# Replacing the two-block layout and its mid-kernel barrier with one block and semaphore hand-overs between the MLP and causal phases

A Trainium2 kernel in raw Bass, reviewed for correctness before it was run.

## The reference

~~~python
import numpy as np
import jax
import jax.numpy as jnp
def _softmax(x, axis=-1):
    return jax.nn.softmax(x, axis=axis)
def _gelu(x):
    return jax.nn.gelu(x, approximate=True)
def _silu(x):
    return jax.nn.silu(x)
def _sigmoid(x):
    return jax.nn.sigmoid(x)
def _layernorm(x, axis=-1, eps=1e-05):
    m = jnp.mean(x, axis=axis, keepdims=True)
    v = jnp.var(x, axis=axis, keepdims=True)
    return (x - m) / jnp.sqrt(v + eps)
def _scatter_add(tgt, idx, src, axis=0):
    return tgt.at[idx].add(src)
def _segment_sum(src, seg, n):
    return jax.ops.segment_sum(src, seg, n)
kernel_name = 'mk_xattn_seq_d2_seqx_r2_98df86'
def setup_inputs(seed: int=0):
    np.random.seed(seed)
    _w = jnp.asarray
    def _rec_inputs():
        import jax
        import jax.numpy as jnp
        _rk = jax.random.key(seed)
        x = -0.0002928 + 1 * jax.random.normal(jax.random.fold_in(_rk, 1), (16, 256, 512), jnp.float32)
        _lenS = 256 - jax.random.randint(jax.random.fold_in(_rk, 7), (16,), 0, max(1, 256 // 4) + 1, jnp.int32)
        _lenS2 = 256 - jax.random.randint(jax.random.fold_in(_rk, 8), (16,), 0, max(1, 256 // 4) + 1, jnp.int32)
        _ctx_1024P = jax.random.normal(jax.random.fold_in(_rk, 11), (16, 16, 512), jnp.float32)
        _ctx_1024c = jax.random.dirichlet(jax.random.fold_in(_rk, 511), 0.3 * jnp.ones((16,), jnp.float32), (16, 256))
        _ctx_1024t = jnp.einsum('bsk,bkd->bsd', _ctx_1024c, _ctx_1024P)
        _ctx_1024t = _ctx_1024t * jax.lax.rsqrt(jnp.mean(jnp.square(_ctx_1024t)) + 1e-12) * 0.953939
        ctx_1024 = -1.39393e-06 + 0.999914 * (_ctx_1024t + 0.3 * jax.random.normal(jax.random.fold_in(_rk, 611), (16, 256, 512), jnp.float32))
        _validS = jnp.arange(256)[None, :] < _lenS[:, None]
        _validS2 = jnp.arange(256)[None, :] < _lenS2[:, None]
        _causal = jnp.tril(jnp.ones((256, 256), dtype=bool))
        mask_BxSxS2_bk0 = jnp.logical_not(jnp.broadcast_to(_validS2[:, None, :], (16, 256, 256)))
        return (x, ctx_1024, mask_BxSxS2_bk0)
    x, ctx_1024, mask_BxSxS2_bk0 = _rec_inputs()
    def _L0_xattn_setup():
        import jax, jax.numpy as jnp
        import numpy as np
        EPS = 1e-05
        def layer_norm(x, w, b):
            mu = jnp.mean(x, axis=-1, keepdims=True)
            var = jnp.var(x, axis=-1, keepdims=True)
            return (x - mu) * jax.lax.rsqrt(var + EPS) * w + b
        key = jax.random.key(seed)
        ks = jax.random.split(key, 12)
        B, N, M, C = (2, 1024, 1024, 512)
        H = 16
        hid = 4 * C
        s = lambda d: 1.0 / np.sqrt(d)
        return {'x': jax.random.normal(ks[0], (B, N, C), jnp.float32), 'context': jax.random.normal(ks[1], (B, M, C), jnp.float32), 'xa_mask': jax.random.bernoulli(ks[2], 0.1, (B, N, M)), 'qn_w': jnp.ones((C,), jnp.float32), 'qn_b': jnp.zeros((C,), jnp.float32), 'cn_w': jnp.ones((C,), jnp.float32), 'cn_b': jnp.zeros((C,), jnp.float32), 'n2_w': jnp.ones((C,), jnp.float32), 'n2_b': jnp.zeros((C,), jnp.float32), 'q_w': jax.random.normal(ks[3], (C, C), jnp.float32) * s(C), 'kv_w': jax.random.normal(ks[4], (C, 2 * C), jnp.float32) * s(C), 'proj_w': jax.random.normal(ks[5], (C, C), jnp.float32) * s(C), 'proj_b': jnp.zeros((C,), jnp.float32), 'fc1_w': jax.random.normal(ks[6], (C, hid), jnp.float32) * s(C), 'fc1_b': jnp.zeros((hid,), jnp.float32), 'fc2_w': jax.random.normal(ks[7], (hid, C), jnp.float32) * s(hid), 'fc2_b': jnp.zeros((C,), jnp.float32)}
    _L0_xattn_all = _L0_xattn_setup()
    _L0_xattn_in = {k: v for k, v in _L0_xattn_all.items() if k in ('qn_w', 'qn_b', 'cn_w', 'cn_b', 'n2_w', 'n2_b', 'q_w', 'kv_w', 'proj_w', 'proj_b', 'fc1_w', 'fc1_b', 'fc2_w', 'fc2_b')}
    del _L0_xattn_all
    def _L1_xattn_setup():
        import jax, jax.numpy as jnp
        import numpy as np
        EPS = 1e-05
        def _layernorm(x, g, b):
            m = jnp.mean(x, axis=-1, keepdims=True)
            v = jnp.mean((x - m) ** 2, axis=-1, keepdims=True)
            return (x - m) / jnp.sqrt(v + EPS) * g + b
        def _mha(x, kv, Wq, Wk, Wv, mask, causal):
            m = mask[:, None]
            Q = jnp.einsum('bsd,hdk->bhsk', x, Wq) * m
            K = jnp.einsum('bsd,hdk->bhsk', kv, Wk) * m
            V = jnp.einsum('bsd,hdk->bhsk', kv, Wv) * m
            energy = jnp.einsum('bhsk,bhtk->bhst', Q, K)
            S = energy.shape[-1]
            lengths = jnp.sum(energy[:, :, 0, :] != 0, axis=-1)
            cols = jnp.arange(S)
            energy = jnp.where(cols[None, None, None, :] >= lengths[:, :, None, None], -jnp.inf, energy)
            if causal:
                energy = jnp.where(cols[None, :] > cols[:, None], -jnp.inf, energy)
            dk = Wq.shape[-1]
            score = jax.nn.softmax(energy / jnp.sqrt(jnp.asarray(dk, energy.dtype)), axis=-1)
            out = jnp.einsum('bhst,bhtk->bhsk', score, V) * m
            B, H, Sx, dkk = out.shape
            return out.transpose(0, 2, 1, 3).reshape(B, Sx, H * dkk)
        key = jax.random.key(seed)
        ks = jax.random.split(key, 20)
        B, S, D, H = (2, 1024, 512, 16)
        dk = D // H
        sd = 0.02
        inp = {'x': jax.random.normal(ks[0], (B, S, D), jnp.float32), 'context': jax.random.normal(ks[1], (B, S, D), jnp.float32), 'Wq1': jax.random.normal(ks[2], (H, D, dk), jnp.float32) * sd, 'Wk1': jax.random.normal(ks[3], (H, D, dk), jnp.float32) * sd, 'Wv1': jax.random.normal(ks[4], (H, D, dk), jnp.float32) * sd, 'Wq2': jax.random.normal(ks[5], (H, D, dk), jnp.float32) * sd, 'Wk2': jax.random.normal(ks[6], (H, D, dk), jnp.float32) * sd, 'Wv2': jax.random.normal(ks[7], (H, D, dk), jnp.float32) * sd, 'ln1_g': jnp.ones((D,), jnp.float32), 'ln1_b': jnp.zeros((D,), jnp.float32), 'ln2_g': jnp.ones((D,), jnp.float32), 'ln2_b': jnp.zeros((D,), jnp.float32), 'ln3_g': jnp.ones((D,), jnp.float32), 'ln3_b': jnp.zeros((D,), jnp.float32), 'fc1_w': jax.random.normal(ks[8], (D, D), jnp.float32) * sd, 'fc1_b': jnp.zeros((D,), jnp.float32), 'fc2_w': jax.random.normal(ks[9], (D, D), jnp.float32) * sd, 'fc2_b': jnp.zeros((D,), jnp.float32)}
        return inp
    _L1_xattn_all = _L1_xattn_setup()
    _L1_xattn_in = {k: v for k, v in _L1_xattn_all.items() if k in ('Wq1', 'Wk1', 'Wv1', 'Wq2', 'Wk2', 'Wv2', 'ln1_g', 'ln1_b', 'ln2_g', 'ln2_b', 'ln3_g', 'ln3_b', 'fc1_w', 'fc1_b', 'fc2_w', 'fc2_b')}
    del _L1_xattn_all
    return {'x': x, 'ctx_1024': ctx_1024, 'mask_BxSxS2_bk0': mask_BxSxS2_bk0, 'L0_xattn_qn_w': _L0_xattn_in['qn_w'], 'L0_xattn_qn_b': _L0_xattn_in['qn_b'], 'L0_xattn_cn_w': _L0_xattn_in['cn_w'], 'L0_xattn_cn_b': _L0_xattn_in['cn_b'], 'L0_xattn_n2_w': _L0_xattn_in['n2_w'], 'L0_xattn_n2_b': _L0_xattn_in['n2_b'], 'L0_xattn_q_w': _L0_xattn_in['q_w'], 'L0_xattn_kv_w': _L0_xattn_in['kv_w'], 'L0_xattn_proj_w': _L0_xattn_in['proj_w'], 'L0_xattn_proj_b': _L0_xattn_in['proj_b'], 'L0_xattn_fc1_w': _L0_xattn_in['fc1_w'], 'L0_xattn_fc1_b': _L0_xattn_in['fc1_b'], 'L0_xattn_fc2_w': _L0_xattn_in['fc2_w'], 'L0_xattn_fc2_b': _L0_xattn_in['fc2_b'], 'L1_xattn_Wq1': _L1_xattn_in['Wq1'], 'L1_xattn_Wk1': _L1_xattn_in['Wk1'], 'L1_xattn_Wv1': _L1_xattn_in['Wv1'], 'L1_xattn_Wq2': _L1_xattn_in['Wq2'], 'L1_xattn_Wk2': _L1_xattn_in['Wk2'], 'L1_xattn_Wv2': _L1_xattn_in['Wv2'], 'L1_xattn_ln1_g': _L1_xattn_in['ln1_g'], 'L1_xattn_ln1_b': _L1_xattn_in['ln1_b'], 'L1_xattn_ln2_g': _L1_xattn_in['ln2_g'], 'L1_xattn_ln2_b': _L1_xattn_in['ln2_b'], 'L1_xattn_ln3_g': _L1_xattn_in['ln3_g'], 'L1_xattn_ln3_b': _L1_xattn_in['ln3_b'], 'L1_xattn_fc1_w': _L1_xattn_in['fc1_w'], 'L1_xattn_fc1_b': _L1_xattn_in['fc1_b'], 'L1_xattn_fc2_w': _L1_xattn_in['fc2_w'], 'L1_xattn_fc2_b': _L1_xattn_in['fc2_b']}
def reference(x, ctx_1024, mask_BxSxS2_bk0, L0_xattn_qn_w, L0_xattn_qn_b, L0_xattn_cn_w, L0_xattn_cn_b, L0_xattn_n2_w, L0_xattn_n2_b, L0_xattn_q_w, L0_xattn_kv_w, L0_xattn_proj_w, L0_xattn_proj_b, L0_xattn_fc1_w, L0_xattn_fc1_b, L0_xattn_fc2_w, L0_xattn_fc2_b, L1_xattn_Wq1, L1_xattn_Wk1, L1_xattn_Wv1, L1_xattn_Wq2, L1_xattn_Wk2, L1_xattn_Wv2, L1_xattn_ln1_g, L1_xattn_ln1_b, L1_xattn_ln2_g, L1_xattn_ln2_b, L1_xattn_ln3_g, L1_xattn_ln3_b, L1_xattn_fc1_w, L1_xattn_fc1_b, L1_xattn_fc2_w, L1_xattn_fc2_b):
    import jax
    import jax.numpy as jnp
    def _L0_xattn_ref(x, context, xa_mask, qn_w, qn_b, cn_w, cn_b, n2_w, n2_b, q_w, kv_w, proj_w, proj_b, fc1_w, fc1_b, fc2_w, fc2_b):
        import jax, jax.numpy as jnp
        import numpy as np
        EPS = 1e-05
        def layer_norm(x, w, b):
            mu = jnp.mean(x, axis=-1, keepdims=True)
            var = jnp.var(x, axis=-1, keepdims=True)
            return (x - mu) * jax.lax.rsqrt(var + EPS) * w + b
        B, N, C = x.shape
        M = context.shape[1]
        H = 16
        D = C // H
        scale = D ** (-0.5)
        xq = layer_norm(x, qn_w, qn_b)
        ctx = layer_norm(context, cn_w, cn_b)
        q = (xq @ q_w).reshape(B, N, H, D)
        kv = (ctx @ kv_w).reshape(B, M, 2, H, D)
        k, v = (kv[:, :, 0], kv[:, :, 1])
        attn = jnp.einsum('bnhd,bmhd->bhnm', q, k) * scale
        neg = -jnp.finfo(attn.dtype).max
        attn = jnp.where(xa_mask[:, None, :, :], neg, attn)
        attn = jax.nn.softmax(attn, axis=-1)
        out = jnp.einsum('bhnm,bmhd->bnhd', attn, v).reshape(B, N, C)
        out = out @ proj_w + proj_b
        x = x + out
        h = layer_norm(x, n2_w, n2_b)
        h = jax.nn.gelu(h @ fc1_w + fc1_b, approximate=False) @ fc2_w + fc2_b
        return x + h
    def _L1_xattn_ref(x, context, Wq1, Wk1, Wv1, Wq2, Wk2, Wv2, ln1_g, ln1_b, ln2_g, ln2_b, ln3_g, ln3_b, fc1_w, fc1_b, fc2_w, fc2_b):
        import jax, jax.numpy as jnp
        import numpy as np
        EPS = 1e-05
        def _layernorm(x, g, b):
            m = jnp.mean(x, axis=-1, keepdims=True)
            v = jnp.mean((x - m) ** 2, axis=-1, keepdims=True)
            return (x - m) / jnp.sqrt(v + EPS) * g + b
        def _mha(x, kv, Wq, Wk, Wv, mask, causal):
            m = mask[:, None]
            Q = jnp.einsum('bsd,hdk->bhsk', x, Wq) * m
            K = jnp.einsum('bsd,hdk->bhsk', kv, Wk) * m
            V = jnp.einsum('bsd,hdk->bhsk', kv, Wv) * m
            energy = jnp.einsum('bhsk,bhtk->bhst', Q, K)
            S = energy.shape[-1]
            lengths = jnp.sum(energy[:, :, 0, :] != 0, axis=-1)
            cols = jnp.arange(S)
            energy = jnp.where(cols[None, None, None, :] >= lengths[:, :, None, None], -jnp.inf, energy)
            if causal:
                energy = jnp.where(cols[None, :] > cols[:, None], -jnp.inf, energy)
            dk = Wq.shape[-1]
            score = jax.nn.softmax(energy / jnp.sqrt(jnp.asarray(dk, energy.dtype)), axis=-1)
            out = jnp.einsum('bhst,bhtk->bhsk', score, V) * m
            B, H, Sx, dkk = out.shape
            return out.transpose(0, 2, 1, 3).reshape(B, Sx, H * dkk)
        mask0 = 1.0 - jnp.all(x == 0, axis=2, keepdims=True).astype(x.dtype)
        z = _mha(x, x, Wq1, Wk1, Wv1, mask0, causal=True)
        x1 = _layernorm(x + z, ln1_g, ln1_b)
        mask1 = 1.0 - jnp.all(x1 == 0, axis=2, keepdims=True).astype(x1.dtype)
        z = _mha(x1, context, Wq2, Wk2, Wv2, mask1, causal=False)
        x2 = _layernorm(x1 + z, ln2_g, ln2_b)
        z = jnp.maximum(x2 @ fc1_w.T + fc1_b, 0.0) * mask0
        z = (z @ fc2_w.T + fc2_b) * mask0
        return _layernorm(x2 + z, ln3_g, ln3_b)
    x = _L0_xattn_ref(x, ctx_1024, mask_BxSxS2_bk0, L0_xattn_qn_w, L0_xattn_qn_b, L0_xattn_cn_w, L0_xattn_cn_b, L0_xattn_n2_w, L0_xattn_n2_b, L0_xattn_q_w, L0_xattn_kv_w, L0_xattn_proj_w, L0_xattn_proj_b, L0_xattn_fc1_w, L0_xattn_fc1_b, L0_xattn_fc2_w, L0_xattn_fc2_b)
    x = _L1_xattn_ref(x, ctx_1024, L1_xattn_Wq1, L1_xattn_Wk1, L1_xattn_Wv1, L1_xattn_Wq2, L1_xattn_Wk2, L1_xattn_Wv2, L1_xattn_ln1_g, L1_xattn_ln1_b, L1_xattn_ln2_g, L1_xattn_ln2_b, L1_xattn_ln3_g, L1_xattn_ln3_b, L1_xattn_fc1_w, L1_xattn_fc1_b, L1_xattn_fc2_w, L1_xattn_fc2_b)
    return x
_drawn_inputs = setup_inputs
def setup_inputs(seed=0):
    import zlib
    import numpy as np
    out = dict(_drawn_inputs(seed))
    spreads = {'L0_xattn_qn_w': (1.0, 0.2),
     'L0_xattn_qn_b': (0.0, 0.458),
     'L0_xattn_cn_w': (1.0, 0.2),
     'L0_xattn_cn_b': (0.0, 0.1),
     'L0_xattn_n2_w': (1.0, 0.2),
     'L0_xattn_n2_b': (0.0, 0.1),
     'L0_xattn_proj_b': (0.0, 0.1),
     'L0_xattn_fc1_b': (0.0, 0.1),
     'L0_xattn_fc2_b': (0.0, 0.1),
     'L1_xattn_ln1_g': (1.0, 0.2),
     'L1_xattn_ln1_b': (0.0, 0.1),
     'L1_xattn_ln2_g': (1.0, 0.2),
     'L1_xattn_ln2_b': (0.0, 0.1),
     'L1_xattn_ln3_g': (1.0, 0.2),
     'L1_xattn_ln3_b': (0.0, 0.1),
     'L1_xattn_fc1_b': (0.0, 0.1),
     'L1_xattn_fc2_b': (0.0, 0.1)}
    factors = {'L1_xattn_Wq1': 3.451, 'L1_xattn_Wk1': 3.424, 'L1_xattn_Wq2': 3.525, 'L1_xattn_Wk2': 3.55}
    for name, (base, spread) in spreads.items():
        noise = np.random.default_rng([zlib.crc32(name.encode()), seed]).standard_normal(out[name].shape)
        drawn = base * np.exp(spread * noise) if base else spread * noise
        out[name] = jnp.asarray(drawn.astype(out[name].dtype))
    for name, factor in factors.items():
        out[name] = (out[name] * factor).astype(out[name].dtype)
    return out
~~~

## The kernel before

This version passed the check below.

Parts that the change does not touch are left out, as marked.

~~~python
import math
from contextlib import ExitStack
import numpy as np
import concourse.bass as bass
from concourse import mybir
F32 = mybir.dt.float32
F32R = mybir.dt.float32r
BF16 = mybir.dt.bfloat16
I32 = mybir.dt.int32
U8 = mybir.dt.uint8
ALU = mybir.AluOpType
ACT = mybir.ActivationFunctionType
AX_X = mybir.AxisListType.X
P = 128
B, S, C = 16, 256, 512
H = 16
DH = C // H
KC = C // P
HC = P // DH
TT = S // P
HID = 4 * C
EPS = 1e-5
SCALE = float(DH) ** -0.5
F32_MAX = float(np.finfo(np.float32).max)
CUT = 2.0 ** 127
TRI = 1e38
UNITS = KC * TT * 2
IT = 16
QUAD = 32
QUADS = P // QUAD
MLP_NT = 4
MLP_TURNS = B * S // (MLP_NT * P)
class Chain:
    def __init__(self, eng, sem, head, per):
        self.eng, self.sem, self.head, self.per = eng, sem, head, per
        self.base, self.k, self.entered = 0, 0, False
    def turn(self, b):
        want = self.per if self.entered else self.head
        assert self.k == want, (self.sem, "steps", self.k, "of", want)
        self.entered = True
        self.base, self.k = self.head + (b - 1) * self.per, 0
    def done(self, ins):
        ins.then_inc(self.sem, 1)
        self.k += 1
    def wait(self):
        self.eng.wait_ge(self.sem, self.base + self.k)
    def hold(self, s):
        hold(self.eng, self.sem, self.base + self.k, s)
def rows(m):
    return m.rearrange("(k p) n -> p k n", p=P)
# ... lines 51 to 54 left out
def tokens(t, b):
    return t[bass.ds(b, 1)].rearrange("o (t p) c -> p (o t) c", p=P)
def hold(eng, sem, value, s):
    eng.wait_ge(sem, value)
    eng.sem_inc(s["held"], 1)
class Signals(dict):
    def __init__(self, nc, phase):
        super().__init__()
        self.nc, self.phase = nc, phase
    def __missing__(self, name):
        self[name] = self.nc.alloc_semaphore(f"{self.phase}_{name}")
        return self[name]
    def clear(self):
        self.nc.clear_and_free_semaphores(list(self.values()))
BASE = 16512
KB = 1024
SLOT = 16 * KB
REST = 8 * SLOT
ROOM_END = 212832
SIZE = {F32: 4, F32R: 4, I32: 4, U8: 1}
# ... lines 75 to 83 left out
class Common:
    def __init__(self, nc):
# ... lines 86 to 92 left out
        self.keep = r("rows_that_count", [P, B * TT])
        self.largest = r("rows_largest", [P, B * TT])
        self.s = Signals(nc, "all")
def banks(nc, kind, names):
    with ExitStack() as ctx:
        return [ctx.enter_context(nc.psum_tensor(f"{kind}_{name}", [P, 512], F32)) for name in names]
OPENING, OPENED, ROOM = "opening", "opened", "room"
# ... lines 100 to 106 left out
PASSES = ((0, 0), (0, 1), (1, 0))
# ... lines 108 to 114 left out
def attention_phase(nc, kind, x_src, ctx_src, mask_src, dst, mats, vecs, common, last):
    masked_ctx, causal, cross = kind == "mask", kind == "causal", kind == "cross"
    lengths = not masked_ctx
    two = not causal
    NP = 4 if two else 2
    NM = len(mats)
    by_quads = causal
    LOADS = IT * QUADS
    normed_at = [nc.dram_tensor(f"mask_normed_{n}", [B, S, C], F32).ap() for n in ("rows", "context")
# ... lines 124 to 134 left out
    SLOTS = {"mask": (0, 1, 2, 3), "causal": (2, 0, 4), "cross": (5, 6, 7, 0, 2)}[kind]
    W = [room(SLOT * i, SLOT)(f"w{m}", [P, 2, KC, C], F32R) for m, i in enumerate(SLOTS)]
    if masked_ctx:
# ... lines 138 to 141 left out
        QK = rest("qk_parts", [P, 2, 4, S], F32R)
# ... lines 143 to 148 left out
        V = r("v", [P, TT, H, DH])
# ... lines 150 to 155 left out
        OT = r("ot", [P, S])
# ... lines 157 to 171 left out
    else:
# ... lines 173 to 179 left out
        QK = r("qk_parts", [P, 2, 4, S], F32R)
        V = r("v", [P, TT, H, DH])
        OT = r("ot", [P, S])
# ... lines 183 to 239 left out
    SC = [where[f"SC{i}"] for i in range(HC)]
    PT, O, W0, W1 = where["PT"], where["O"], where["W0"], where["W1"]
    HALF = C // 2
    T_BANK = (W1, O) if causal else (SC[2], SC[3], SC[2], SC[3])
# ... lines 244 to 253 left out
    QK_BANK = W1 if cross else W0
    V_BANK = W0 if cross else W1
    POST_BANK = (W1, O) if cross else (SC[2], O)
    PT_BANK = (SC[0], SC[1], PT, PT)
    END_BANK = (W0, PT, SC[2], SC[3])
# ... lines 259 to 271 left out
    NV = len(where_vecs()) + (2 if cross else 0)
    WIDTH = (P, S) if causal else (S, S)
    FROM = (0, P) if causal else (0, S)
    def sync(sp):
# ... lines 276 to 313 left out
        def load_vecs():
            for to, frm in where_vecs():
                sp.dma_start(to, frm, allow_slow_non_contiguous=masked_ctx).then_inc(s["vec_loaded"], IT)
            if cross:
                for i in range(2):
                    sp.dma_start(gb_col[:, i, :], vecs[i].rearrange("(k p) -> p k", p=P),
                                 allow_slow_non_contiguous=True).then_inc(s["vec_loaded"], IT)
        if masked_ctx:
            load_rows(0, first=True)
            load_vecs()
            load_matrix(0)
            load_matrix(1)
            load_mask(0, first=True)
            load_matrix(2)
            sp.dma_start(p_bias[:], vecs[4].partition_broadcast(P)).then_inc(s["bias_loaded"], IT)
            load_matrix(3)
            yield OPENED
        if causal:
            sp.wait_ge(last["t_lo"], KC * MLP_TURNS)
            load_rows(0, first=True)
            load_matrix(0)
            load_matrix(1)
            sp.wait_ge(last["x_biased"], MLP_NT * MLP_TURNS)
            sp.wait_ge(last["xn_ready"], MLP_NT * MLP_TURNS)
            load_matrix(2)
            sp.wait_ge(last["f2_step"], (HID // P - 1) * (MLP_TURNS - 1) + 4)
            load_vecs()
            yield OPENED
            sp.wait_ge(common.s["mlp_stored"], IT * MLP_TURNS)
        if cross:
            sp.wait_ge(last["w_lo_done"], 3 * KC)
            sp.wait_ge(last["last_seen"], 1)
            for i in range(3):
                load_matrix(i)
            yield OPENING
            load_matrix(3)
            load_matrix(4)
            sp.wait_ge(last["t_ps"], 2 * B)
            sp.wait_ge(last["x_seen"], B)
            load_rows(0, first=True)
            yield OPENING
            sp.wait_ge(last["v_ps"], 2 * B)
            load_vecs()
            yield OPENING
            load_rows(1)
            yield OPENED
            sp.wait_ge(common.s["causal_stored"], IT * B + 1)
            sp.sem_inc(common.s["past_causal"], 1)
        else:
            load_rows(1)
        def turn(b, prev=True, nxt=True, after=True, late=True):
            ending = cross and not nxt
            if ending and b == B - 1:
                sp.wait_ge(s["t_ps"], NP * B)
                sp.wait_ge(s["x_seen"], B)
                sp.dma_start(x_in[:], tokens(x_src, B - 1)).then_inc(s["last_loaded"], IT)
            if prev and not (ending and b == B):
                if masked_ctx:
                    hold(sp, stored, IT * (b - 1) + 1, s)
                else:
                    hold(sp, s["res_free"], b, s)
                sp.dma_start(res[:], tokens(x_src, b - 1)).then_inc(s["res_loaded"], IT)
# ... lines 376 to 386 left out
            if not cross and prev:
                store(b - 1)
        sp.sem_inc(stored, 1)
        sp.sem_inc(s["res_free"], 1)
        if causal:
            yield ROOM
        yield from turn(0, prev=False, late=False)
        yield from turn(1, late=False)
        with sp.Fori(2, B - 2) as b:
            yield from turn(b)
        yield from turn(B - 2, after=False)
# ... lines 398 to 402 left out
        if cross:
            for t in range(TT):
                sp.wait_ge(s["tail_ready"], t + 1)
                sp.dma_start(tokens(dst, B - 1)[:, t], c_in[:, t]).then_inc(stored, IT)
            sp.sem_inc(common.s["past_cross"], 1)
            sp.wait_ge(stored, IT * (B + 1) + 1)
    def gpsimd(pool):
# ... lines 410 to 429 left out
        if causal:
            pool.wait_ge(last["f2_step"], (HID // P - 1) * (MLP_TURNS - 1) + 4)
            pool.memset(tri[:], 0.0).then_inc(s["tri_chain"], 1)
            pool.wait_ge(s["tri_chain"], 1)
# ... lines 434 to 494 left out
        def last_norm(b):
# ... lines 496 to 504 left out
            if causal:
                pool.sem_inc(s["res_free"], 1)
        def last_gain(b):
            gain, shift = (g3, b3) if cross else (g_rep, b_rep)
# ... lines 509 to 514 left out
            pool.wait_ge(s["out_ready"], b)
        def turn(b, prev=True, cur=True, nxt=True):
            if masked_ctx:
                if nxt:
# ... lines 519 to 591 left out
            pool.wait_ge(s["rstd_ready"], 1)
            for t in range(TT):
                pool.tensor_scalar(c_in[:, t], c_in[:, t], minus_mean[:, TT + t:TT + t + 1],
                                   rstd[:, TT + t:TT + t + 1], ALU.add, ALU.mult).then_inc(s["x_ready"], 2)
            constants()
            yield OPENED
        if causal:
            yield OPENING
            query0(0, 0)
            yield OPENED
        if cross:
            masked_context(0)
            yield OPENING
            query0(0, 0)
            yield OPENING
            query0(0, 1)
            yield OPENING
            masked_context(1)
            query0(0, 2)
            yield OPENING
            query0(0, 3)
            yield OPENED
        pool.wait_ge(s["vec_loaded"], IT * NV)
        if masked_ctx:
            pool.wait_ge(s["bias_loaded"], IT)
        yield from turn(0, prev=False)
        with pool.Fori(1, B - 1) as b:
            yield from turn(b)
        if cross:
            pool.wait_ge(common.s["past_causal"], 4)
            last.clear()
        yield from turn(B - 1, nxt=False)
        yield from turn(B, cur=False, nxt=False)
        if cross:
            pool.wait_ge(common.s["past_cross"], 4)
            s.clear()
    def scalar(act):
        def matrix_hi(i, quarters=range(KC)):
            act.wait_ge(s[f"stage_loaded{i}"], IT)
            for k in quarters:
                act.activation(W[i][:, 0, k], raw[i][:, k], ACT.Copy, scale=-SCALE if i == 0 else 1.0
                               ).then_inc(s["w_hi_done"], 1)
        def turned(b, k):
            act.wait_ge(s["t_ps"], NP * b + k + 1)
            if masked_ctx:
                at = 2 * (k // 2)
                for i in range(2):
                    ch = 2 * (k % 2) + i
                    ins = act.activation(t32[k // 2][:, k % 2, i, :], turned_rows(b, k)[:, i], ACT.Identity,
                                         scale=wcol[:, at, ch:ch + 1], bias=wcol[:, at + 1, ch:ch + 1])
                ins.then_inc(s["t_act"], 1)
                return
            if causal and k == 1 and (not isinstance(b, int) or b > 0):
                act.wait_ge(s["v_ps"], 2 * b)
            to = (xT if k < 2 else cT)[0][:, 2 * (k % 2):2 * (k % 2) + 2, :]
            act.activation(to, turned_rows(b, k), ACT.Copy).then_inc(s["t_hi"], 1)
        def qk(b, c):
            n = KC * b + c + 1
# ... lines 650 to 654 left out
            G = QK_BANK
# ... lines 656 to 680 left out
        def attended(b, c):
            n = KC * b + c + 1
            act.wait_ge(s["av_done"], n)
            if lengths:
                act.wait_ge(s["nan_done"], n)
                ins = act.activation(OT[:], O[:, 0:S], ACT.Identity, bias=nan0[:, c % KC:c % KC + 1])
# ... lines 687 to 992 left out
            turned(0, 0)
            turned(0, 1)
            yield OPENING
            matrix_hi(1)
            yield OPENING
            matrix_hi(2)
            yield OPENING
            qk(0, 0)
            values(0, 0)
            qk(0, 1)
            yield OPENED
        if cross:
            for i in range(3):
                for k in range(KC):
                    matrix_hi(i, (k,))
                    yield OPENING
            for k in range(4):
                turned(0, k)
                yield OPENING
            qk(0, 0)
            yield OPENING
            qk(0, 1)
            yield OPENING
            for u in (0, 1, 2):
                exps(0, u)
            yield OPENED
            act.wait_ge(s["vec_loaded"], IT * NV)
        yield from turn(0, False, True, True)
        if cross:
            act.wait_ge(common.s["causal_stored"], IT * B + 1)
            act.sem_inc(common.s["past_causal"], 1)
            act.wait_ge(s["w_lo_done"], NM * KC)
        with act.Fori(1, B - 1) as b:
            yield from turn(b, True, True, True)
        yield from turn(B - 1, True, True, False)
        yield from turn(B, True, False, False)
        if cross:
            act.sem_inc(common.s["past_cross"], 1)
    def vector(dve):
        head = {"mask": 8, "causal": 13, "cross": 14}[kind]
        per = {"mask": 6, "causal": 17, "cross": 23}[kind]
        chain = Chain(dve, s["chain"], head, per)
        def matrix_lo(i, quarters=range(KC)):
            for k in quarters:
                dve.wait_ge(s["w_hi_done"], KC * i + k + 1)
                dve.scalar_tensor_tensor(out=W[i][:, 1, k], in0=raw[i][:, k], scalar=-SCALE if i == 0 else 1.0,
                                         in1=W[i][:, 0, k].bitcast(F32), op0=ALU.mult, op1=ALU.subtract
                                         ).then_inc(s["w_lo_done"], 1)
        def turn_over(b, k):
            if masked_ctx:
                if k % 2 == 0:
                    dve.wait_ge(s[f"quads_loaded{k // 2}"], LOADS * b)
                dve.wait_ge(s["t_lo"], NP * (b - 1) + k + 1)
                dve.transpose(turned_rows(b, k).rearrange("p c (a j) -> p c a j", j=QUAD),
                              quads[k // 2][:].rearrange("p a (i c) -> p c a i", c=KC)[:, 2 * (k % 2):2 * (k % 2) + 2]
                              ).then_inc(s["t_ps"], 1)
                return
            if k == 0:
                dve.wait_ge(s["x_loaded"], LOADS * (b + 1))
            if isinstance(b, int) and b == 0:
                dve.wait_ge(last["t_act"], KC * MLP_TURNS)
            elif not isinstance(b, int) or b > 1:
                dve.wait_ge(s["t_lo"], NP * (b - 1) + k + 1)
# ... lines 1056 to 1058 left out
        def front(b):
# ... lines 1060 to 1087 left out
            else:
                chain.done(dve.tensor_reduce(big[:], x_in[:], AX_X, ALU.max, apply_absolute_value=True))
        def rows_seen(b):
            chain.wait()
            largest = common.largest[:, bass.ds(b * TT, TT)] if causal else big[:]
            dve.tensor_scalar(m_next[:], largest, 0.0, None, ALU.not_equal).then_inc(s["x_seen"], 1)
        def turned(b, k):
            dst_t = (xT if k < 2 else cT)
# ... lines 1096 to 1107 left out
        def qk_lo(b, c):
            r = c % 2
            G = QK_BANK
# ... lines 1111 to 1133 left out
        def masks_and_minima(b, u):
# ... lines 1135 to 1139 left out
            if cross:
                dve.wait_ge(s["s_ready"], KC * b + c + 1)
                ins = dve.tensor_reduce(low[:, u % 4, :], SC[h][:].rearrange("p (t k) -> p t k", t=TT), AX_X,
                                        ALU.min)
            else:
# ... lines 1145 to 1210 left out
        def project(b, t):
# ... lines 1212 to 1215 left out
            if t == 1:
                dve.wait_ge(s["proj_read"], TT * b + 1)
                dve.sem_inc(s["out_ready"], 1)
        def hidden_parts(b, p):
            sl = slice(2 * p, 2 * p + 2)
# ... lines 1221 to 1225 left out
        def fed(b, t):
# ... lines 1227 to 1236 left out
            if t == TT - 1:
                chain.hold(s)
                dve.sem_inc(s["res_free"], 1)
        def rows_kept(b):
            chain.done(dve.tensor_copy(m_cur[:], m_next[:]))
            if causal:
                chain.done(dve.tensor_copy(keep[:, bass.ds(b * TT, TT)], m_next[:]))
            chain.hold(s)
        def mask_turn(b, prev, cur, nxt, after=True):
            if cur and prev:
                minima(b, 0)
# ... lines 1248 to 1301 left out
                    turned(b + 1, k)
            if prev:
                project(b, 1)
            normed(b, 2)
            over_sums(b, 3)
            if nxt:
                qk_lo(b + 1, 0)
                mask_floats(b + 1)
            else:
                yield ROOM
                yield ROOM
            if nxt and after:
                front(b + 2)
            elif nxt:
                yield ROOM
                dve.sem_inc(s["chain"], 2)
                chain.k += 2
        def causal_turn(b, prev, cur, nxt):
            first = not prev
            if cur:
                minima(b, 0)
            if nxt:
                turn_over(b + 1, 0)
                turn_over(b + 1, 1)
            if not nxt:
                yield ROOM
            if cur:
                cuts(b, 1)
            else:
                yield ROOM
            if prev:
                attended(b, -1)
            if cur:
                rows_kept(b)
                qk_lo(b, 2)
            if not nxt:
                yield ROOM
            if prev:
                add_z(b)
            if cur:
                minima(b, 1)
            else:
                yield ROOM
            if first:
                yield ROOM
                yield ROOM
                yield ROOM
            if prev:
                row_stats()
                ln_var(b, 0)
            if cur:
                cuts(b, 2)
                attended(b, 0)
                qk_lo(b, 3)
            if nxt:
                turned(b + 1, 0)
                turned(b + 1, 1)
# ... lines 1359 to 1493 left out
        def cross_end(b):
# ... lines 1495 to 1541 left out
            for t in range(TT):
                dve.wait_ge(s["tail_rstd"], t + 1)
                dve.scalar_tensor_tensor(out=c_in[:, t], in0=c_in[:, t], scalar=rstd[1][:, t:t + 1], in1=b3[:],
                                         op0=ALU.mult, op1=ALU.add).then_inc(s["tail_ready"], 1)
        def turn(b, prev=True, cur=True, nxt=True, after=True):
            if prev and cur:
                chain.turn(b)
# ... lines 1549 to 1552 left out
            else:
                yield from mask_turn(b, prev, cur, nxt, after) if masked_ctx else causal_turn(b, prev, cur, nxt)
        dve.sem_inc(s["z_done"], 1)
        dve.sem_inc(s["proj_read"], 1)
        if masked_ctx:
            front(0)
# ... lines 1559 to 1562 left out
            turned(0, 2)
            turned(0, 3)
            matrix_lo(2)
            mask_floats(0)
            qk_lo(0, 0)
            minima(0, 0)
            front(1)
            qk_lo(0, 1)
            yield OPENED
        if causal:
            dve.wait_ge(last["y_seen"], 1)
            rows_seen(0)
            turn_over(0, 0)
            turn_over(0, 1)
            yield OPENING
            matrix_lo(0)
            yield OPENING
            turned(0, 0)
            turned(0, 1)
            yield OPENING
            matrix_lo(1)
            yield OPENING
            matrix_lo(2)
            yield OPENING
            qk_lo(0, 0)
            cuts(0, 0)
            qk_lo(0, 1)
            yield OPENED
            dve.tensor_reduce(common.largest[:, (MLP_TURNS - 1) * MLP_NT:], common.mlp_rows[:], AX_X, ALU.max,
                              apply_absolute_value=True).then_inc(s["last_seen"], 1)
            dve.wait_ge(s["last_seen"], 1)
            dve.wait_ge(s["tri_done"], 2)
        if cross:
            for i in range(3):
                for k in range(KC):
                    matrix_lo(i, (k,))
                    yield OPENING
            front(0)
            yield OPENING
            rows_seen(0)
            yield OPENING
            turned(0, 0)
            turned(0, 1)
            yield OPENING
            turned(0, 2)
            yield OPENING
            turned(0, 3)
            yield OPENING
            qk_lo(0, 0)
            yield OPENING
            cuts(0, 0)
            yield OPENING
            qk_lo(0, 1)
            yield OPENING
            minima(0, 0)
            yield OPENING
            cuts(0, 1)
            qk_lo(0, 2)
            yield OPENING
            front(1)
            rows_kept(0)
            rows_seen(1)
            yield OPENING
            minima(0, 1)
            yield OPENED
        dve.wait_ge(s["vec_loaded"], IT * NV)
        yield from turn(0, prev=False)
        if cross:
            dve.wait_ge(common.s["causal_stored"], IT * B + 1)
            dve.sem_inc(common.s["past_causal"], 1)
        with dve.Fori(1, B - 2 if masked_ctx else B - 1) as b:
            yield from turn(b)
        if masked_ctx:
            yield from turn(B - 2, after=False)
        yield from turn(B - 1, nxt=False)
        yield from turn(B, cur=False, nxt=False)
        if cross:
            dve.sem_inc(common.s["past_cross"], 1)
    def tensor(pe):
        def turn_over(b, k):
            src = x_in if k < 2 else c_in
            if k % 2 == 0:
                if masked_ctx and k == 0 and isinstance(b, int) and b == 0:
                    pe.wait_ge(s["first_ready"], TT)
                elif masked_ctx:
                    pe.wait_ge(s["x_ready"], 4 * b + k + 2)
                elif k == 0:
                    pe.wait_ge(s["x_loaded"], IT * (b + 1))
                else:
                    pe.wait_ge(s["c_masked"], TT * (b + 1))
            for i in range(2):
                ch = 2 * (k % 2) + i
                for t in range(TT):
                    tile = (src[:, t].rearrange("p (f k) -> p k f", k=KC)[:, ch] if spread(0)
                            else src[:, t, ch * P:(ch + 1) * P])
                    ins = pe.transpose(t_bank(b, k)[:, i * S + t * P:i * S + (t + 1) * P], tile, ident[:])
# ... lines 1659 to 1686 left out
        def scores(b, c):
            n = KC * b + c + 1
            r = c % 2
            pe.wait_ge(s["qk_lo"], n)
            if lengths:
                pe.wait_ge(s["cut_ready"], n)
            if c > 0 or not isinstance(b, int) or b > 0:
                pe.wait_ge(s["exp_done"], UNITS * b + HC * c)
                pe.wait_ge(s["copied"], UNITS * b + HC * c - 2)
            for qt in range(TT):
                at = slice(FROM[qt], FROM[qt] + WIDTH[qt])
                for m, (a, p) in enumerate(PASSES):
                    for h in range(HC):
                        own = slice(h * DH, (h + 1) * DH)
                        ins = pe.matmul(SC[h][:, at], QK[own, r, 1 - a, qt * P:(qt + 1) * P],
                                        QK[own, r, 2 + p, 0:WIDTH[qt]], start=(m == 0),
                                        stop=(masked_ctx and m == 2))
                if lengths:
                    for h in range(HC):
                        own = slice(h * DH, (h + 1) * DH)
                        ins = pe.matmul(SC[h][:, at], ones[own, :], cut[own, r, 0:WIDTH[qt]],
                                        start=False, stop=True)
            ins.then_inc(s["s_ready"], 1)
        def turn_probs(b, u):
# ... lines 1711 to 2208 left out
        if causal:
            yield OPENING
            pe.wait_ge(last["gelu"], HID // P * MLP_TURNS)
            first_queries()
            first_keys()
# ... lines 2214 to 2239 left out
            yield OPENING
            pe.wait_ge(s["qk_lo"], 1)
            queries(0, 1)
            yield OPENING
            pe.wait_ge(last["copied"], UNITS * (B - 1) + 12)
            energies0(0, 0)
            keys(0, 1, 0)
            yield OPENING
            keys(0, 1, 1)
            pe.wait_ge(s["len_ready"], 1)
            yield OPENING
            pe.wait_ge(last["exp_done"], UNITS * B)
            pe.wait_ge(last["copied"], UNITS * B - 2)
            scores(0, 0)
            yield OPENING
            pe.wait_ge(s["qk_lo"], 2)
            queries(0, 2)
            yield OPENING
            keys(0, 2)
            turn_probs(0, 0)
            pe.wait_ge(last["copied"], UNITS * B)
            energies0(0, 1)
            pe.wait_ge(s["w_lo_done"], 3 * KC)
            values(0, 0, 0)
            turn_probs(0, 1)
            yield OPENED
        pe.wait_ge(s["w_lo_done"], 3 * KC)
        yield from turn(0, False, True, True)
        if cross:
            pe.sem_inc(common.s["past_causal"], 1)
        pe.wait_ge(s["w_lo_done"], NM * KC)
        with pe.Fori(1, B - 1) as b:
            yield from turn(b, True, True, True)
        yield from turn(B - 1, True, True, False)
        yield from turn(B, True, False, False)
        if cross:
            pe.sem_inc(common.s["past_cross"], 1)
    return s, (sync, gpsimd, scalar, vector, tensor)
def mlp_phase(nc, x_src, dst, normed, w1, w2, n_w, n_b, b1, b2, common, last):
    NT, TURNS = MLP_NT, MLP_TURNS
    N = NT * P
    MH = HID // P
    x_t = x_src.rearrange("b s c -> (b s) c").rearrange("(n t p) c -> n p t c", t=NT, p=P)
    d_t = dst.rearrange("b s c -> (b s) c").rearrange("(n t p) c -> n p t c", t=NT, p=P)
    n_t = normed.rearrange("b s c -> (b s) c").rearrange("(n t p) c -> n p t c", t=NT, p=P)
    n_q = normed.rearrange("b s c -> (b s) c").rearrange("(n r) c -> n r c", r=N)
    r = Room(nc, "mlp", REST, 75 * KB)
    xn = r("xn", [P, NT, C])
    xT = [r(f"xT_{part}", [P, KC, N], F32R) for part in ("hi", "lo")]
    hT = [r(f"hT_{part}", [P, 2, N], F32R) for part in ("hi", "lo")]
    xT32 = r("xT", [P, 2, N])
    x = r("x", [P, NT, C])
    stage = r("stage", [P, 2, 4, 512])
    y = common.mlp_rows = r("y", [P, NT, C])
    h32 = r("h32", [P, 2, N])
    b2r = r("b2r", [P, C])
    ncol = r("ncol", [P, 2, KC])
# ... lines 2297 to 2304 left out
    ACC = ACC[2:] + ACC[:2]
# ... lines 2306 to 2311 left out
    VECS = 2 * QUADS + 2
    by_quad = stage[:, 0].rearrange("p k n -> p (k n)").rearrange("p (a f) -> p a f", f=P)
    W = [Room(nc, "mlp", SLOT * i, SLOT)(f"w{n}", [P, 2, 4, 512], F32R) for n, i in enumerate((2, 1, 0, 3, 4, 5, 6, 7))]
    def part_of(w, i):
        return W[i][:, w]
    def sync(sp):
# ... lines 2318 to 2332 left out
        for i, v in enumerate((n_w, n_b)):
            for q in range(QUADS):
                sp.dma_start(ncol[q * QUAD:(q + 1) * QUAD, i, :],
                             v.rearrange("(i k) q -> i k q", i=QUAD)[:, :, q:q + 1].rearrange("i k o -> i (k o)"),
                             allow_slow_non_contiguous=True).then_inc(s["vec_loaded"], IT)
        for to, frm in ((b1col[:], b1), (b2r[:], b2.partition_broadcast(P))):
            sp.dma_start(to, frm).then_inc(s["vec_loaded"], IT)
# ... lines 2340 to 2347 left out
        sp.wait_ge(common.s["mask_stored"], IT * B + 1)
        sp.sem_inc(common.s["past_mask"], 1)
        def turn(b, last=False):
            if not last:
# ... lines 2352 to 2358 left out
            hold(sp, s["out_ready"], b + 1, s)
            sp.dma_start(d_t[bass.ds(b, 1)].rearrange("o p t c -> p (o t) c"), y[:]).then_inc(stored, IT)
        turn(0)
        with sp.Fori(1, TURNS - 1) as b:
            turn(b)
        yield ROOM
        turn(TURNS - 1, last=True)
    def gpsimd(pool):
        def power(b):
            pool.wait_ge(s["var_ready"], b + 1)
            pool.tensor_tensor(rstd[:], rstd[:], common.half[:], ALU.pow).then_inc(s["rstd_ready"], 1)
        def residual(b, first=False):
            if not first:
                pool.wait_ge(stored, IT * b)
                pool.wait_ge(s["y_seen"], b)
            for t in range(NT):
                pool.tensor_tensor(y[:, t], x[:, t], b2r[:], ALU.add).then_inc(s["x_biased"], 1)
        power(0)
        yield OPENING
        pool.wait_ge(s["vec_loaded"], VECS * IT)
        pool.wait_ge(s["w_lo"], 8)
        residual(0, first=True)
        yield OPENED
        with pool.Fori(0, TURNS - 1) as b:
            power(b + 1)
            residual(b + 1)
        pool.wait_ge(common.s["past_mask"], 4)
        last.clear()
        yield ROOM
    def scalar(act):
        def matrix_hi(i, quarters=range(4)):
            act.wait_ge(s[f"stage_loaded{i % 2}"], IT * (i // 2 + 1))
            for k in quarters:
                act.activation(part_of(0, i)[:, k, :], stage[:, i % 2, k, :], ACT.Copy).then_inc(s["w_hi"], 1)
        def turned(b, k):
            act.wait_ge(s["t_ps"], KC * b + k + 1)
            if k >= 2:
                act.wait_ge(s["t_lo"], KC * b + k - 1)
            act.activation(xT32[:, k % 2, :], TB[k % 2][:], ACT.Identity, scale=ncol[:, 0, k:k + 1],
                           bias=ncol[:, 1, k:k + 1]).then_inc(s["t_act"], 1)
        def gelu(b, m):
            act.wait_ge(s["f1_ps"], MH * b + m + 1)
            act.activation(h32[:, m % 2, :], F1[m % 2][:], ACT.Gelu, bias=b1col[:, m:m + 1]).then_inc(s["gelu"], 1)
        matrix_hi(0, (0,))
        yield OPENING
        act.wait_ge(s["vec_loaded"], VECS * IT)
        turned(0, 0)
        turned(0, 1)
        yield OPENING
        matrix_hi(0, (1,))
        yield OPENING
        matrix_hi(0, (2, 3))
        yield OPENING
        turned(0, 2)
        turned(0, 3)
        yield OPENING
        matrix_hi(1, (0,))
# ... lines 2416 to 2424 left out
        for m in range(1, MH):
# ... lines 2426 to 2434 left out
            if m < 7:
                matrix_hi(m + 1, (2, 3) if m == 1 else range(4))
        act.sem_inc(common.s["past_mask"], 1)
        turned(1, 2)
        turned(1, 3)
        with act.Fori(1, TURNS - 1) as b:
            for m in range(MH):
                if m == MH - 1:
# ... lines 2443 to 2451 left out
    def vector(dve):
        dve.sem_inc(s["acc_read"], 1)
        def norm(b):
            dve.wait_ge(s["x_loaded"], IT * (b + 1))
# ... lines 2456 to 2499 left out
        def finish(b):
# ... lines 2501 to 2505 left out
            dve.wait_ge(s["acc_read"], NT * (b + 1) + 1)
            dve.sem_inc(s["out_ready"], 1)
        def rows_seen(b):
            dve.tensor_reduce(common.largest[:, bass.ds(b * NT, NT)], y[:], AX_X, ALU.max, apply_absolute_value=True
                              ).then_inc(s["y_seen"], 1)
        norm(0)
# ... lines 2512 to 2534 left out
        def turn(b, first=False):
# ... lines 2536 to 2553 left out
            finish(b)
        turn(0, first=True)
        dve.sem_inc(common.s["past_mask"], 1)
        with dve.Fori(1, TURNS - 1) as b:
            turn(b)
        for m in range(MH):
# ... lines 2560 to 2565 left out
    def tensor(pe):
# ... lines 2567 to 2626 left out
        pe.wait_ge(last["qk_lo"], KC * B)
        hidden(0, 0, first=True)
        yield OPENING
        pe.wait_ge(last["proj_read"], TT * (B - 1) + 1)
        hidden(0, 1, first=True)
        yield OPENED
        yield from turn(0, first=True)
        pe.sem_inc(common.s["past_mask"], 1)
        with pe.Fori(1, TURNS - 1) as b:
            yield from turn(b)
        yield from turn(TURNS - 1, last=True)
    return s, (sync, gpsimd, scalar, vector, tensor)
def two_layers(nc, a, out):
    x1 = nc.dram_tensor("after_attention0", [B, S, C], F32).ap()
    x2 = nc.dram_tensor("after_layer0", [B, S, C], F32).ap()
    x3 = nc.dram_tensor("after_attention1", [B, S, C], F32).ap()
    kv = a["L0_xattn_kv_w"]
    common = Common(nc)
    phases = [attention_phase(nc, "mask", a["x"], a["ctx_1024"], a["mask_BxSxS2_bk0"], x1,
                              [a["L0_xattn_q_w"], kv[:, 0:C], kv[:, C:2 * C], a["L0_xattn_proj_w"]],
                              [a["L0_xattn_qn_w"], a["L0_xattn_qn_b"], a["L0_xattn_cn_w"], a["L0_xattn_cn_b"],
                               a["L0_xattn_proj_b"]], common, None)]
    normed = nc.dram_tensor("normed_rows", [B, S, C], F32).ap()
    phases.append(mlp_phase(nc, x1, x2, normed, a["L0_xattn_fc1_w"], a["L0_xattn_fc2_w"], a["L0_xattn_n2_w"],
                            a["L0_xattn_n2_b"], a["L0_xattn_fc1_b"], a["L0_xattn_fc2_b"], common, phases[0][0]))
    phases.append(attention_phase(nc, "causal", x2, None, None, x3,
                                  [a["L1_xattn_Wq1"], a["L1_xattn_Wk1"], a["L1_xattn_Wv1"]],
                                  [a["L1_xattn_ln1_g"], a["L1_xattn_ln1_b"]], common, phases[1][0]))
    phases.append(attention_phase(nc, "cross", x3, a["ctx_1024"], None, out,
                                  [a["L1_xattn_Wq2"], a["L1_xattn_Wk2"], a["L1_xattn_Wv2"], a["L1_xattn_fc1_w"],
                                   a["L1_xattn_fc2_w"]],
                                  [a["L1_xattn_ln2_g"], a["L1_xattn_ln2_b"], a["L1_xattn_fc1_b"], a["L1_xattn_fc2_b"],
                                   a["L1_xattn_ln3_g"], a["L1_xattn_ln3_b"]], common, phases[2][0]))
    engines = (nc.sync, nc.gpsimd, nc.scalar, nc.vector, nc.tensor)
    programs = [[program(eng) for program, eng in zip(phase[1], engines)] for phase in phases] + [[None] * 5]
    def run(pair, e):
        for n in pair:
            side_by_side(programs[n][e], programs[n + 1][e])
    for pair in ((0, 1), (2, 3)):
        with nc.Block() as block:
            @block.sync
            def _(sp):
                run(pair, 0)
            @block.scalar
            def _(act):
                run(pair, 2)
            @block.vector
            def _(dve):
                run(pair, 3)
            @block.tensor
            def _(pe):
                run(pair, 4)
            @block.gpsimd
            def _(pool):
                run(pair, 1)
        if pair[0] == 0:
            phases[1][0].clear()
            nc.all_engine_barrier()
    common.s.clear()
    nc.all_engine_barrier()
COLUMNS = ("L0_xattn_qn_w", "L0_xattn_qn_b", "L0_xattn_cn_w", "L0_xattn_cn_b", "L0_xattn_n2_w", "L0_xattn_n2_b",
           "L0_xattn_fc1_b", "L1_xattn_fc1_b")
def laid_out(name, a):
    a = np.asarray(a)
    if name.startswith("mask"):
        return np.ascontiguousarray(a)
    if "_Wq" in name or "_Wk" in name or "_Wv" in name:
        return np.ascontiguousarray(a.transpose(1, 0, 2)).reshape(C, C)
    if name in ("L1_xattn_fc1_w", "L1_xattn_fc2_w"):
        return np.ascontiguousarray(a.T)
    if name in COLUMNS:
        return np.ascontiguousarray(a.reshape(-1, P).T)
    return np.ascontiguousarray(a)
def kernel(**inputs):
    import concourse.bacc as _bacc
    from concourse.bass_utils import run_bass_kernel_spmd as _run
    nc = _bacc.Bacc("TRN2", target_bir_lowering=False, num_devices=1)
    arrays, args = {}, {}
    for name, value in inputs.items():
        v = laid_out(name, value)
        arrays[f"in_{name}"] = v
        args[name] = nc.dram_tensor(f"in_{name}", v.shape, mybir.dt.from_np(v.dtype), kind="ExternalInput").ap()
    out = nc.dram_tensor("out", [B, S, C], F32, kind="ExternalOutput").ap()
    two_layers(nc, args, out)
    r = _run(nc, [arrays], core_ids=[0])
    return r.results[0]["out"]
~~~

## The change

The four phases now run inside a single block, so no all-engine barrier stands between the MLP phase and the causal attention phase. The MLP semaphores are cleared by GpSimd late in the causal phase, once the other four engines have raised `past_mlp`. A new signal, `mask_cleared`, keeps every engine out of the second pair until the mask semaphores have been cleared and can be used again. The reduction of the last MLP rows moves into the first causal turn, and of the first three cross matrix loads only the third waits for it.

~~~diff
--- before.py
+++ after.py
@@ -339,12 +339,14 @@
             sp.wait_ge(last["f2_step"], (HID // P - 1) * (MLP_TURNS - 1) + 4)
             load_vecs()
             yield OPENED
             sp.wait_ge(common.s["mlp_stored"], IT * MLP_TURNS)
+            sp.sem_inc(common.s["past_mlp"], 1)
         if cross:
             sp.wait_ge(last["w_lo_done"], 3 * KC)
-            sp.wait_ge(last["last_seen"], 1)
             for i in range(3):
+                if i == 2:
+                    sp.wait_ge(last["last_seen"], 1)
                 load_matrix(i)
             yield OPENING
             load_matrix(3)
             load_matrix(4)
@@ -616,10 +618,10 @@
             pool.wait_ge(s["bias_loaded"], IT)
         yield from turn(0, prev=False)
         with pool.Fori(1, B - 1) as b:
             yield from turn(b)
-        if cross:
-            pool.wait_ge(common.s["past_causal"], 4)
+        if lengths:
+            pool.wait_ge(common.s["past_causal" if cross else "past_mlp"], 4)
             last.clear()
         yield from turn(B - 1, nxt=False)
         yield from turn(B, cur=False, nxt=False)
         if cross:
@@ -1017,8 +1019,10 @@
                 exps(0, u)
             yield OPENED
             act.wait_ge(s["vec_loaded"], IT * NV)
         yield from turn(0, False, True, True)
+        if causal:
+            act.sem_inc(common.s["past_mlp"], 1)
         if cross:
             act.wait_ge(common.s["causal_stored"], IT * B + 1)
             act.sem_inc(common.s["past_causal"], 1)
             act.wait_ge(s["w_lo_done"], NM * KC)
@@ -1326,8 +1330,12 @@
             if not nxt:
                 yield ROOM
             if cur:
                 cuts(b, 1)
+                if first:
+                    dve.tensor_reduce(common.largest[:, (MLP_TURNS - 1) * MLP_NT:], common.mlp_rows[:], AX_X,
+                                      ALU.max, apply_absolute_value=True).then_inc(s["last_seen"], 1)
+                    dve.wait_ge(s["last_seen"], 1)
             else:
                 yield ROOM
             if prev:
                 attended(b, -1)
@@ -1587,11 +1595,8 @@
             qk_lo(0, 0)
             cuts(0, 0)
             qk_lo(0, 1)
             yield OPENED
-            dve.tensor_reduce(common.largest[:, (MLP_TURNS - 1) * MLP_NT:], common.mlp_rows[:], AX_X, ALU.max,
-                              apply_absolute_value=True).then_inc(s["last_seen"], 1)
-            dve.wait_ge(s["last_seen"], 1)
             dve.wait_ge(s["tri_done"], 2)
         if cross:
             for i in range(3):
                 for k in range(KC):
@@ -1626,8 +1631,10 @@
             minima(0, 1)
             yield OPENED
         dve.wait_ge(s["vec_loaded"], IT * NV)
         yield from turn(0, prev=False)
+        if causal:
+            dve.sem_inc(common.s["past_mlp"], 1)
         if cross:
             dve.wait_ge(common.s["causal_stored"], IT * B + 1)
             dve.sem_inc(common.s["past_causal"], 1)
         with dve.Fori(1, B - 2 if masked_ctx else B - 1) as b:
@@ -2264,8 +2271,10 @@
             turn_probs(0, 1)
             yield OPENED
         pe.wait_ge(s["w_lo_done"], 3 * KC)
         yield from turn(0, False, True, True)
+        if causal:
+            pe.sem_inc(common.s["past_mlp"], 1)
         if cross:
             pe.sem_inc(common.s["past_causal"], 1)
         pe.wait_ge(s["w_lo_done"], NM * KC)
         with pe.Fori(1, B - 1) as b:
@@ -2383,8 +2392,9 @@
             power(b + 1)
             residual(b + 1)
         pool.wait_ge(common.s["past_mask"], 4)
         last.clear()
+        pool.sem_inc(common.s["mask_cleared"], 1)
         yield ROOM
     def scalar(act):
         def matrix_hi(i, quarters=range(4)):
             act.wait_ge(s[f"stage_loaded{i % 2}"], IT * (i // 2 + 1))
@@ -2658,31 +2668,30 @@
                                   [a["L1_xattn_ln2_g"], a["L1_xattn_ln2_b"], a["L1_xattn_fc1_b"], a["L1_xattn_fc2_b"],
                                    a["L1_xattn_ln3_g"], a["L1_xattn_ln3_b"]], common, phases[2][0]))
     engines = (nc.sync, nc.gpsimd, nc.scalar, nc.vector, nc.tensor)
     programs = [[program(eng) for program, eng in zip(phase[1], engines)] for phase in phases] + [[None] * 5]
-    def run(pair, e):
+    def run(pair, e, eng):
+        if pair[0]:
+            eng.wait_ge(common.s["mask_cleared"], 1)
         for n in pair:
             side_by_side(programs[n][e], programs[n + 1][e])
-    for pair in ((0, 1), (2, 3)):
-        with nc.Block() as block:
+    with nc.Block() as block:
+        for pair in ((0, 1), (2, 3)):
             @block.sync
             def _(sp):
-                run(pair, 0)
+                run(pair, 0, sp)
             @block.scalar
             def _(act):
-                run(pair, 2)
+                run(pair, 2, act)
             @block.vector
             def _(dve):
-                run(pair, 3)
+                run(pair, 3, dve)
             @block.tensor
             def _(pe):
-                run(pair, 4)
+                run(pair, 4, pe)
             @block.gpsimd
             def _(pool):
-                run(pair, 1)
-        if pair[0] == 0:
-            phases[1][0].clear()
-            nc.all_engine_barrier()
+                run(pair, 1, pool)
     common.s.clear()
     nc.all_engine_barrier()
 COLUMNS = ("L0_xattn_qn_w", "L0_xattn_qn_b", "L0_xattn_cn_w", "L0_xattn_cn_b", "L0_xattn_n2_w", "L0_xattn_n2_b",
            "L0_xattn_fc1_b", "L1_xattn_fc1_b")
~~~

## The check

The check is the build for the chip, then a run in the instruction-level simulator with its race detector on. The run must end, and the outputs must be finite and agree with the reference within bounds. The ways it can end:

A. it passes
B. a data race: two accesses to the same memory (SBUF, PSUM or DRAM) that nothing orders, a PSUM bank conflict among them
C. a semaphore race: a wait that different increments can meet, or an increment or clear that is not ordered with a wait and can change what the wait sees
D. deadlock or hang: instructions wait on each other for ever, whether the build finds the cycle, the simulator stops, or the run times out
E. NaN or inf turns up in an output or on the way
F. wrong values: finite, but they differ from the reference by more than the check allows
G. a read of memory that was never written or still holds another tile's data, or an access out of bounds
H. the build refuses the kernel: no space, an operand or instruction that the hardware rules do not allow, or a check of the builder such as low-precision accumulation
I. the chip stops the program with an error

## The review, before the run

The removed block end, clear and barrier ordered everything after `yield OPENED` in the causal phase behind all MLP compute. Each such ordering that is still needed between two engines now needs a semaphore.

**`mask_cleared` (least trust).**
- `Signals.__missing__` allocates a semaphore when its name is first used.
- In pair 0, sync, scalar, vector and tensor are traced before gpsimd, and none of them names `mask_cleared`.
- The first use is `pool.sem_inc(common.s["mask_cleared"], 1)`, directly after `last.clear()`. That call is `clear_and_free_semaphores` on the mask phase's list.
- If the allocator hands freed numbers out again, `mask_cleared` is an old mask semaphore that holds a count of 1 or more until the clear runs.
- `eng.wait_ge(common.s["mask_cleared"], 1)` is then a wait that old mask increments can also meet. The wait meant to order engines behind the clear is not itself ordered behind it.

Whether another path orders each engine behind the clear:
- Vector: `cuts(0, 0)` in the opening probably depends on GpSimd's `query0(0, 0)`, which follows the clear. Probably ordered.
- Tensor and scalar: probably ordered the same way, through `energies0`.
- Sync: its last opening waits are `x_biased` at 4*8 = 32, `xn_ready`, and `f2_step` at 15*7+4 = 109. GpSimd finishes `x_biased` before the clear, and `f2_step` comes from the MLP steps. Nothing visible orders sync behind the clear.

In run time the clear should come early in MLP turn 7 and sync much later, so values should be right. A race detector can still object.

**`past_mlp`.** Sync, scalar, vector and tensor each add 1, and GpSimd waits for 4 before `last.clear()`. Sync adds after `mlp_stored` reaches 16*8; the others add after turn 0. Visible uses of MLP semaphores in the causal phase, such as `last["t_act"]`, occur at b == 0 or in the opening. The last `f2_step` increments may have no waiter. Program order on the tensor engine and the final accumulator read should cover them.

**Second clear.** `phases[1][0].clear()` is gone, so the MLP set is cleared once. The freed numbers reach only names first used later in GpSimd's trace. Live semaphores now include MLP, causal and cross together, which should still fit.

**`mlp_rows` (y).** The reduce reads y after `finish`, which waits on `acc_read`. Sync has waited for `mlp_stored` before any cross load. `load_matrix(2)` waits for `last_seen`, while loads 0 and 1 no longer do. This is safe only if just `raw[2]` overlaps y, and the addresses are not shown. The other MLP buffers are finished by the time `mlp_stored` is full.

**`largest`.** The moved reduce writes columns 28 to 31, read by `rows_seen(14)` and `rows_seen(15)` on the same engine behind `dve.wait_ge(s["last_seen"], 1)`. Safe.

**Deadlock.** Sync now blocks on `last_seen` before its turn 0. Vector must first pass `minima(0,0)`, `turn_over(1,*)` and `cuts(0,1)`. The second batch's rows come from `load_rows(1)`, issued before `yield ROOM`, and `load_vecs` is issued before `OPENED`. No cycle is visible.

**PSUM.** Causal scores may use the MLP's `ACC` banks. `scores(0,0)` waits for `qk_lo` and `cut_ready` from vector. That covers `finish(7)` only if vector's last opening piece comes after it. The omitted lines leave some doubt. The Trainium skill's PSUM page says a same-bank, same-quadrant collision is an error, not a stall.

**Block bodies.** Each engine decorator is now used twice in one block, with `pair` captured by the closure. This is right if a body is traced at decoration; late tracing would run pair (2, 3) twice.

**Numerics, shapes and layouts.** No arithmetic changed.

Chances: A 0.37, B 0.12, C 0.40, D 0.04, E 0.005, F 0.015, G 0.01, H 0.03, I 0.01.

Forecast: C.

## The result

The version failed with a semaphore race.

~~~text
SemaphoreRace: SP (I-5372) waits for semaphore $104 all_mask_cleared >= 1 but is not ordered after Pool (I-5343) (cleared it to 0), which can make it false again: on hardware the wait may pass before that, after it, or never.
~~~

## The repair

A later version passed the same check. Against the failing version:

~~~diff
--- before.py
+++ after.py
@@ -2385,21 +2385,22 @@
         power(0)
         yield OPENING
         pool.wait_ge(s["vec_loaded"], VECS * IT)
         pool.wait_ge(s["w_lo"], 8)
         residual(0, first=True)
         yield OPENED
         with pool.Fori(0, TURNS - 1) as b:
             power(b + 1)
             residual(b + 1)
+        cleared = common.s["mask_cleared"]
         pool.wait_ge(common.s["past_mask"], 4)
         last.clear()
-        pool.sem_inc(common.s["mask_cleared"], 1)
+        pool.sem_inc(cleared, 1)
         yield ROOM
     def scalar(act):
         def matrix_hi(i, quarters=range(4)):
             act.wait_ge(s[f"stage_loaded{i % 2}"], IT * (i // 2 + 1))
             for k in quarters:
                 act.activation(part_of(0, i)[:, k, :], stage[:, i % 2, k, :], ACT.Copy).then_inc(s["w_hi"], 1)
         def turned(b, k):
             act.wait_ge(s["t_ps"], KC * b + k + 1)
             if k >= 2:
~~~

## Why

The fault is the order in which `mask_cleared` gets its semaphore number. `Signals.__missing__` allocates a number the first time a name is looked up while the program is traced. In the failing version the first lookup is in the MLP phase's GpSimd program:

`last.clear()`
`pool.sem_inc(common.s["mask_cleared"], 1)`

For pair (0, 1) the sync, scalar, vector and tensor bodies are traced first, and none of them names `mask_cleared`. Their waits, `eng.wait_ge(common.s["mask_cleared"], 1)`, run only when `pair[0]` is nonzero, so they are traced with pair (2, 3). GpSimd's line is therefore first, and the line above it has just called `clear_and_free_semaphores` on the mask phase's list. The new name takes one of the numbers just freed.

In the message this number is $104. It appears as `all_mask_cleared`, because `Common` builds its signals with the prefix "all". The clear it names is Pool's I-5343. Every other clear in the printed code, those of the MLP, causal and cross sets and the final `common.s.clear()`, is traced after the SP wait, so if instruction numbers follow trace order, I-5343 is the clear of the mask set.

At run time one hardware semaphore then has two lives:

1. During the mask phase it counts under its old name.
2. Pool clears it to 0.
3. Pool adds 1 under the name `mask_cleared`.
4. SP waits for at least 1.

The wait in step 4 is meant to prove that step 2 is over. A count left from step 1 can already satisfy it, so SP can pass before the clear. Passing the wait therefore does not order SP after the clear, and the message says so.

No other printed line orders SP behind the clear. SP's waits in the causal opening, before the gate, are `t_lo` at 4*8 = 32, `x_biased` at 4*8 = 32, `xn_ready` at 32 and `f2_step` at 15*7+4 = 109. GpSimd raises its last `x_biased` before it clears, so that wait proves only that the clear is near. The others show no printed link to a step that follows the clear, and the message says that SP is not ordered after it.

Any other name that takes a freed mask number is sheltered once the gate holds. Engines traced before GpSimd in the first pair cannot have given a new name a number that is freed only later, and GpSimd's own later uses follow the clear in its program. Uses traced in the second pair, such as `past_mlp`, stand behind the gate. Only the gate itself cannot stand behind the gate.

The repair has two working lines. `cleared = common.s["mask_cleared"]` moves the lookup in front of `last.clear()`, and `pool.sem_inc(cleared, 1)` uses the stored result. This is the first clear in the program, so no number has been freed yet. The gate gets a number outside the cleared list and stays at 0 until Pool's increment, which follows the clear in Pool's own program. A wait for at least 1 can now be met only after the clear.

This is a cure, not a silencing: no wait or check was dropped, and the later version passed. The position of `cleared = ...` relative to `pool.wait_ge(common.s["past_mask"], 4)` should not matter, as long as it comes before the clear (not run).

The other edits stayed as they were in the version that passed, so they do not by themselves cause this failure: the `past_mlp` hand-over, the moved reduction, the later `last_seen` wait and the single block.

The evidence does not settle which mask signal held $104 before, or what count it carried. It does not show the allocator's code; reuse is inferred from the message and from a repair that changes only the lookup's place. It also does not show whether the scalar, vector and tensor waits would have been reported too.

## On a chip

It can do harm on a chip: the tool message says that on hardware the wait may pass before the clear, after it, or never, and an SP that passed early could lose a later increment to the clear or act on a stale count. In the code the clear follows closely on `residual` of the last MLP turn and SP's gate comes after more waits, so a run would probably come out right, but nothing guarantees it. This rests on the message and the code; no run on a chip is shown.

## The review in hindsight

The forecast was right. The step that decided it was to trace allocation separately from execution: "The first use is `pool.sem_inc(common.s["mask_cleared"], 1)`, directly after `last.clear()`", together with the note that no engine traced earlier names the signal. From there it asked which engines another path orders behind the clear, and found "Nothing visible orders sync behind the clear". SP is the engine in the message.

The review left open whether the allocator reuses freed numbers, which the printed code does not show, and gave A nearly the weight of C. It also kept apart the likely timing, in which the clear comes first, and the missing order, which is what the checker reports.

## What to carry to other kernels

When semaphores are allocated on first use and freed in the middle of a program, find the trace line at which each new name is first looked up and compare it with the line that frees. A signal that announces a clear must take its number before that clear, or it can inherit a number from the set being cleared, old count included. Check this when a barrier is replaced by a semaphore hand-over, because the barrier also sheltered recycled numbers. For each wait on the new signal, ask whether an earlier life of the same number could satisfy it.
